# A change to a kernel

A Trainium2 kernel in Tile. Each change is traced through the code before it is run; then its result is given, and at the end why.

## The inputs

From the reference program:

~~~python
kernel_name = 'mk_adj_resnorm_d4_adj_256_9939f9'
~~~

The reference program's inputs, by name, type and shape:

~~~text
x: float32 [3327, 256]
adj: int32 [3327, 3327]
L0_gnn_Wq: float32 [128, 256]
L0_gnn_Wk: float32 [128, 256]
L1_gnn_W: float32 [256, 256]
L1_gnn_a: float32 [512, 1]
L2_gnn_Wq: float32 [256, 256]
L2_gnn_bq: float32 [256]
L2_gnn_Wk: float32 [256, 256]
L2_gnn_bk: float32 [256]
L2_gnn_Wv: float32 [256, 256]
L2_gnn_bv: float32 [256]
L3_gnn_W0: float32 [256, 256]
L3_gnn_W1: float32 [256, 256]
L3_gnn_a1: float32 [512, 1]
L3_gnn_W2: float32 [256, 256]
L3_gnn_a2: float32 [512, 1]
L3_gnn_W3: float32 [256, 256]
L3_gnn_a3: float32 [512, 1]
~~~

## The kernel

This version passes the check below. Parts that the changes do not touch are left out, as marked.

~~~python
from collections import deque
from contextlib import ExitStack
import concourse.bass as bass
import concourse.tile as tile
from concourse import bass_isa, mybir
from concourse._compat import with_exitstack
F32 = mybir.dt.float32
I32 = mybir.dt.int32
U8 = mybir.dt.uint8
U16 = mybir.dt.uint16
BF16 = mybir.dt.bfloat16
AF = mybir.ActivationFunctionType
ALU = mybir.AluOpType
AX = mybir.AxisListType
PSUM = bass.MemoryType.PSUM
DRAM = bass.MemoryType.DRAM
P = 128
D = 256
H = 128
LA = 2
CH = 512
ALPHA = 0.01
BETA = 1.0 - ALPHA
# ... lines 24 to 28 left out
def gnn_stack(ctx: ExitStack, tc: tile.TileContext, a: dict, N: int, out: bass.AP):
    nc = tc.nc
    NT = (N + P - 1) // P
    NP = NT * P
    NB = (NP + CH - 1) // CH
    LASTP = N - (NT - 1) * P
    assert LASTP == P - 1
    def bw(b):
        return min(CH, NP - b * CH)
    def tiles_of(b):
        return range(4 * b, min(4 * b + 4, NT))
    const = ctx.enter_context(tc.tile_pool(name="const", bufs=1))
    big = ctx.enter_context(tc.tile_pool(name="big", bufs=1))
    wts = ctx.enter_context(tc.tile_pool(name="wts", bufs=1))
    cols = ctx.enter_context(tc.tile_pool(name="cols", bufs=2))
    mpool = ctx.enter_context(tc.tile_pool(name="mpool", bufs=2))
    work = ctx.enter_context(tc.tile_pool(name="work", bufs=2))
# ... lines 46 to 48 left out
    def bank(name):
        return ps_b.tile([P, CH], F32, tag="pb", name=name)
# ... lines 51 to 55 left out
    ones = const.tile([P, P], F32, name="ones")
    nc.vector.memset(ones, 1.0)
    turned = bank("turned")
    for _ in range(8):
        nc.tensor.matmul(turned[:, :P], ones, ones, start=True, stop=True)
    count = work.tile([P, D], F32, tag="ejunk", name="count", bufs=2)[:, :P]
# ... lines 62 to 69 left out
    part = work.tile([P, D], F32, tag="ejunk", name="part", bufs=2)[:, :P]
    nc.vector.memset(part, 1.0 / (4 * P))
    for k in range(4):
        nc.tensor.matmul(turned[:, :P], count, part, start=(k == 0), stop=(k == 3))
    ident = const.tile([P, P], F32, name="ident")
    nc.vector.tensor_tensor(ident, turned[:, :P], count, ALU.is_equal)
    V = [
# ... lines 77 to 83 stand in the diff
    t_d = {
        k: [dram.tile([P, 4 * H + 1], F32, name=f"t{k}_d{p}") for p in range(NT // 2)]
        for k in ("0", "2", "3a", "3b", "3c")
# ... lines 87 to 91 left out
    def load(name, shape, src, pool=wts, tag=None):
        t = pool.tile(shape, F32, tag=tag or name, name=name)
        nc.sync.dma_start(t, src)
        return t
    def load_w(name, pool=wts, tag=None):
        src = a[name].rearrange("(h p) n -> p h n", p=P)
        return load("w_" + name, [P, 2, a[name].shape[1]], src, pool, tag)
    def load_unused(name):
        t = FT[NB - 1][:, :, D:]
# ... lines 101 to 103 left out
    def rsqrt(dst, v, n, eng=nc.vector, tag="rs"):
        g = cols.tile([P, n], I32, tag=tag + "_g", name="rs_g")
        eng.tensor_scalar(g, v.bitcast(I32), -0.5, MAGIC, ALU.mult, ALU.add)
        y = g.bitcast(F32)
        vh = cols.tile([P, n], F32, tag=tag + "_v", name="rs_v")
        eng.tensor_scalar(vh, v, -0.5 * 0.375**3, None, ALU.mult)
        def step(out, q, c, f):
            if eng is nc.vector:
                eng.scalar_tensor_tensor(out, q, c, f, ALU.add, ALU.mult)
            else:
                h = cols.tile([P, n], F32, tag=tag + "_h", name="rs_h")
                eng.tensor_scalar(h, q, c, None, ALU.add)
                eng.tensor_tensor(out, h, f, ALU.mult)
        q = cols.tile([P, n], F32, tag=tag + "_q", name="rs_q")
        eng.tensor_tensor(q, y, y, ALU.mult)
        eng.tensor_tensor(q, q, v, ALU.mult)
# ... lines 120 to 124 left out
        eng.tensor_tensor(q, z, z, ALU.mult)
        eng.tensor_tensor(q, q, vh, ALU.mult)
# ... lines 127 to 139 left out
    def gat_rows(key, wt, v):
        c = wts.tile([P, 4], F32, tag="wa", name="wa")
        nc.scalar.copy(
# ... lines 143 to 148 stand in the diff
        rt = wts.tile([4, P], F32, tag="rt", name="rt")
        nc.scalar.copy(rt, pr[:4, :P])
        nc.sync.dma_start(a_d[key].rearrange("o (c n) -> (o c) n", n=P), rt)
        tag = {"3b": "row_1", "3c": "row_3a"}.get(key, "row_" + key)
        r = wts.tile([P, 2, D], F32, tag=tag, name="row_" + key)
        nc.sync.dma_start(
            r.rearrange("p i n -> p (i n)"),
# ... lines 156 to 161 stand in the diff
        w["1"] = load_w("l1_w")
        wt = load_unused("l1_wt")
        v = load_a("1")
        yield
        yield from gat_rows("1", wt, v)
    def setup2():
        wq = load_w("l2_wq", wts, "scratch1")
        wk = load_w("l2_wk", wts, "scratch2")
        bq = load("bq", [P, 2], a["l2_bq"])
        w["v"] = load_w("l2_wvt")
        bv = wts.tile([P, D], F32, tag="bv", name="bv")
# ... lines 173 to 185 left out
        G = wts.tile([P, 2, D], F32, tag="G", name="G")
        nc.scalar.copy(G.rearrange("p s d -> p (s d)"), pg)
# ... lines 188 to 198 left out
        u = wts.tile([P, 2], F32, tag="u", name="u")
        nc.scalar.copy(u, pu[:, :2])
        w["G"], w["u"] = G, u
    def setup3a():
        w0t = load_w("l3_w0t", wts, "scratch1")
        w1 = load_w("l3_w1", wts, "scratch2")
# ... lines 205 to 217 left out
        w01 = wts.tile([P, 2, D], F32, tag="w01", name="w01")
        nc.scalar.copy(w01.rearrange("p s d -> p (s d)"), pw)
        w["3a"] = w01
        yield
        c = wts.tile([P, 4], F32, tag="w1a", name="w1a")
        nc.scalar.copy(c, times(w1t, v))
        yield
        yield from gat_rows("3a", w0t, c)
    def setup3(key, n, tag):
        w[key] = load_w(f"l3_w{n}", wts, tag)
        wt = load_w(f"l3_w{n}t", wts, "scratch1")
# ... lines 229 to 236 left out
    def load_xT(g):
        wd = bw(g)
        xT = work.tile([P, 2, CH], F32, tag="x4k", name="xT", bufs=2)
        src = a["xT"].rearrange("(h p) n -> p h n", p=P)
        if g == 0:
            for q, c in ((nc.scalar, 0), (nc.sync, D)):
                q.dma_start(xT[:, :, c : c + D], src[:, :, c : c + D])
        else:
            nc.sync.dma_start(xT[:, :, :wd], src[:, :, g * CH : g * CH + wd])
        xTs[g] = xT
    def load_x(g):
# ... lines 248 to 253 stand in the diff
    def keys0(g):
        wd, n = bw(g), len(tiles_of(g))
        xT = xTs[g]
# ... lines 257 to 264 left out
        sq = work.tile([P, CH], F32, tag="u", name="qsq", bufs=2)
        nc.scalar.activation(sq[:, :wd], pm[:, :wd], AF.Square)
        nc.scalar.copy(FT[g][:, 0, :wd], pm[:, :wd])
        yield
        pn = bank("pn0") if g > 0 else ps_o.tile([P, D + 1], F32, tag="po", name="pn0")
        for k in range(n):
            nc.tensor.matmul(
                pn[:, k : k + 1], sq[:, k * P : (k + 1) * P], ones[:, :1], start=True, stop=True
# ... lines 273 to 279 left out
        else:
            nc.scalar.copy(v[:, :n], pn[:, :n])
            lengths(rq[:, 4 * g : 4 * g + n], v[:, :n], n)
    def queries0(g):
        wd, n = bw(g), len(tiles_of(g))
        xT = xTs[g]
        ss = cols.tile([P, 4], F32, tag="kss", name="kss")
        kr = FT[g][:, 1, :].rearrange("p (k h) -> p k h", h=H)
        banks = [bank("pk") for _ in range(2 if g == 0 else 1)]
# ... lines 289 to 298 left out
        if g > 0:
            nc.scalar.copy(FT[g][:, 1, :wd], banks[0][:, :wd])
            yield
        src = [
# ... lines 303 to 321 left out
        for k in range(n):
# ... lines 323 to 326 left out
            else:
                nc.scalar.mul(kr[:, k, :], src[k], rk[:, k : k + 1])
# ... lines 329 to 332 left out
        nc.scalar.copy(FT[g][:, 1, :wd], pt[:, :wd])
    masks = {}
    def new_mask(b):
        return mpool.tile([P, NT * CH], U8, tag="mask", name="mask")
    def mask(b, j, n=1):
        wd = bw(b)
# ... lines 339 to 345 left out
    adj_order = deque((b, j) for b in range(NB) for j in range(0, NT, 2))
    def load_adj():
# ... lines 348 to 350 left out
        wd = bw(b)
        st = work.tile([P, 2 * CH], I32, tag="stage", name="stage", bufs=4)
        src = a["adj_a"][b] if wd == CH else a["adj_z"]
        nc.sync.dma_start(st[:, : 2 * wd], src[:, j * wd : (j + 2) * wd])
        stages[b, j] = st
    def take_adj(b, j):
        wd = bw(b)
# ... lines 358 to 360 left out
        else:
            t_ = work.tile([P, 2 * CH], BF16, tag="a", name="pos", bufs=4)
            nc.scalar.activation(t_[:, : 2 * wd], st, AF.Relu)
            nc.scalar.activation(mask(b, j, 2), t_[:, : 2 * wd], AF.Sign)
    def add_adj(b, j):
        wd = bw(b)
        st = stages.pop((b, j))[:, : 2 * wd]
        if j == 0:
            acc = work.tile([P, CH], I32, tag="u", name="acc", bufs=2)
            adj_sum[b] = acc[:, :wd]
            nc.vector.tensor_tensor(adj_sum[b], st[:, :wd], st[:, wd:], ALU.add)
        else:
            acc = adj_sum[b]
            for h in range(2):
                nc.vector.tensor_tensor(
                    acc, acc, st[:, h * wd : (h + 1) * wd], ALU.add
                )
    anyadj = {}
# ... lines 379 to 385 stand in the diff
        pa = bank("pasum")
        for k in range(n):
            nc.tensor.transpose(
                pa[:, k * P : (k + 1) * P], af[:, k * P : (k + 1) * P], ident
            )
        am = cols.tile([P, 4], F32, tag="am0", name="am0")
        nc.vector.tensor_reduce(
            am[:, :n], pa[:, :wd].rearrange("p (k q) -> p k q", q=P), AX.X, ALU.add
        )
        nc.vector.tensor_scalar(am[:, :n], am[:, :n], 0.0, 0.5, ALU.is_gt, ALU.mult)
# ... lines 396 to 402 stand in the diff
        return e
    def weights0(b, j):
        wd = bw(b)
# ... lines 406 to 413 left out
        nc.tensor.matmul(
            ps[:, :wd],
            FT[j // 4][:, 0, (j % 4) * P : (j % 4 + 1) * P],
            FT[b][:, 1, :wd],
            start=True,
# ... lines 419 to 425 stand in the diff
            nc.scalar.activation(t_[:, c], ps[:, c], AF.Exp, scale=rq[:, j : j + 1])
            nc.vector.scalar_tensor_tensor(
                e[:, c], t_[:, c], 0.0, mask(b, j)[:, c], ALU.add, ALU.mult
# ... lines 429 to 433 left out
    def block2(b):
        wd = bw(b)
        g = work.tile([P, 2, CH], F32, tag="x4k", name="gT", bufs=2)
        for o in range(2):
            pm = bank("pgq")
            for h in range(2):
                nc.tensor.matmul(
                    pm[:, :wd],
                    w["G"][:, h, o * P : (o + 1) * P],
                    FT[b][:, h, :wd],
# ... lines 444 to 446 left out
            nc.scalar.activation(
                g[:, o, :wd], pm[:, :wd], AF.Identity, bias=w["u"][:, o : o + 1]
# ... lines 449 to 451 left out
        nc.vector.tensor_reduce(
            gm, g[:, :, :wd], AX.X, ALU.max, apply_absolute_value=True
        )
        nc.vector.tensor_tensor(gm, gm, gm, ALU.mult)
# ... lines 456 to 459 left out
        nc.tensor.matmul(pn[:, :1], ones, g1, start=True, stop=True)
# ... lines 461 to 465 left out
        nc.vector.tensor_tensor(off, off, n2, ALU.mult)
        nc.vector.tensor_scalar(off, off, -1.0, 80.0, ALU.mult, ALU.add)
        nc.vector.tensor_scalar(off, off, 0.0, None, ALU.min)
        gq[b] = g, off
        if 0 < b < NB - 1:
# ... lines 471 to 502 left out
    def sum_keys(p):
        a11, a12, a21, a22 = keys_of(p)
        if KPAIRS[p] is None:
            s1, s2, s3, s4 = wsum
        else:
# ... lines 508 to 511 left out
            s1, s2, s3, s4 = (x[:, i, :] for i in range(4))
# ... lines 513 to 517 left out
    def pair_weights(b, p):
# ... lines 519 to 522 left out
        s1, s2, s3, s4 = ksum[p]
        add = ALU.add
        x = [work.tile([P, CH], F32, tag="a", name="ex2", bufs=4) for _ in range(2)]
        c12, c22 = (t[:, D:] for t in x)
        def two(*pairs):
            ps = bank("ps2")
            for i, (l, r) in enumerate(pairs):
# ... lines 530 to 538 left out
        def weights(k):
            nc.scalar.activation(x[k], x[k], AF.Exp, bias=off, scale=1.0 / D**0.5)
            return masked(b, 2 * p + k, x[k])
        m12 = two((a11, b11), (a12, b21))
        m67 = two((s2, t2), (s3, t3))
        nc.scalar.copy(c22, m12[:, :D])
# ... lines 545 to 548 left out
        m45 = two((a22, t4), (s1, t1))
# ... lines 550 to 553 left out
        m3 = two((s4, b22))
        nc.vector.tensor_tensor(c12, c12, m3[:, :D], add)
        yield weights(0)
    def weights2(b, j):
        wd = bw(b)
        g, off = gq[b]
        ps = bank("ps")
        for h in range(2):
            nc.tensor.matmul(
                ps[:, :wd],
                FT[j // 4][:, h, (j % 4) * P : (j % 4 + 1) * P],
                g[:, h, :wd],
                start=(h == 0),
                stop=(h == 1),
            )
        t_ = work.tile([P, CH], F32, tag="a", name="ex", bufs=4)
        nc.scalar.activation(
# ... lines 571 to 579 stand in the diff
            self.rh = cols.tile([P, NT], F32, tag="rh", name="rh")
            self.nrh = cols.tile([P, NT], F32, tag="nrh", name="nrh")
            self.u = {}
        def scores(self, t, x):
            for i in range(2):
                jk = work.tile([P, D], F32, tag="ejunk", name="ejunk", bufs=2)
                nc.vector.tensor_tensor_reduce(
# ... lines 587 to 591 left out
                    ALU.mult,
                    ALU.add,
                    self.sd[:, i, t : t + 1],
                )
# ... lines 596 to 615 stand in the diff
                self.th[:, lo:hi], d, AF.Exp, bias=self.nd, scale=ALPHA
            )
            nc.scalar.activation(self.rh[:, lo:hi], d, AF.Exp, bias=self.nc)
            nc.vector.tensor_scalar(
                self.nrh[:, lo:hi], self.rh[:, lo:hi], -1.0, None, ALU.mult
            )
        def rows(self, b):
            n = len(tiles_of(b))
            pr = bank("psr")
            nc.tensor.transpose(pr[:n, :P], self.sd[:, 0, 4 * b : 4 * b + n], ident)
            r = cols.tile([4, P], F32, tag="srow", name="srow")
            nc.scalar.copy(r[:n], pr[:n, :P])
            nc.sync.dma_start(s_d[b].rearrange("o (k p) -> (o k) p", p=P), r[:n])
        def block(self, b):
            wd = bw(b)
            u = work.tile([P, CH], F32, tag="u", name="u", bufs=2)
            nc.sync.dma_start(
                u[:, :wd], s_d[b].rearrange("o n -> (o n)").partition_broadcast(P)
            )
# ... lines 635 to 641 stand in the diff
            wd = bw(b)
            t_ = work.tile([P, CH], F32, tag="a", name="re", bufs=4)
            nc.scalar.activation(
                t_[:, :wd],
                self.u[b][:, :wd],
                AF.Relu,
# ... lines 648 to 657 stand in the diff
                self.rh[:, j : j + 1],
                mask(b, j),
                ALU.add,
                ALU.mult,
            )
            return e
# ... lines 664 to 672 stand in the diff
    def combine(key, p, v, e=None):
        b1, b2 = v[2 * p], v[2 * p + 1]
        b11, b12, b21, b22 = b1[:, H:D], b1[:, :H], b2[:, H:D], b2[:, :H]
        if (key, p) in kept or key == "0":
# ... lines 677 to 679 left out
        if (key, p) in kept:
            tsums[kept[key, p], p] = t
        t1, t2, t3, t4 = (t[:, c : c + H] for c in (0, H + 1, 2 * H + 1, 3 * H + 1))
        if e is None:
            nc.gpsimd.memset(t[:, H : H + 1], 1.0)
            nc.vector.tensor_tensor(t1, b12, b11, ALU.subtract)
            nc.vector.tensor_tensor(t3, b22, b12, ALU.subtract)
        else:
            one = t[:, H : H + 1]
            nc.vector.tensor_scalar(one, e[:, :1], 0.0, None, ALU.is_ge)
            nc.vector.scalar_tensor_tensor(t1, b12, one, b11, ALU.mult, ALU.subtract)
            nc.vector.scalar_tensor_tensor(t3, b22, one, b12, ALU.mult, ALU.subtract)
        nc.vector.tensor_tensor(t2, b22, t1, ALU.subtract)
        nc.vector.tensor_tensor(t4, t2, b21, ALU.subtract)
        nc.sync.dma_start(t_d[key][p], t)
    def fetch_tsum(key, b, p):
# ... lines 696 to 705 stand in the diff
        nc.vector.tensor_tensor(s1, e21, e22, ALU.add)
        nc.vector.tensor_tensor(s2, s1, e11, ALU.subtract)
        nc.vector.tensor_tensor(s4, e12, s2, ALU.subtract)
        return e11, e12, e22, s1, s2, s3, s4
    def places(pos, b):
# ... lines 711 to 720 left out
        return {
            k: [(g, pos[g][:, c : c + n]) for g, c, n in v[: bw(b) // D]]
            for k, v in m.items()
        }
    def products(pos, b, p, es, v):
        e11, e12, e22, s1, s2, s3, s4 = es
        t = tsums.pop((b, p))
        b1, b2 = v[2 * p], v[2 * p + 1]
        where = places(pos, b)
        todo = []
        x = {1: e11, 2: e12, 3: s4, 4: e22, 5: s1, 6: s2, 7: s3}
# ... lines 732 to 743 left out
        ):
            if i < len(where[k]):
                g, o = where[k][i]
                todo.append((g, o, x[k][:, i * P : (i + 1) * P], y[k]))
        banks = [t[0] for t in todo]
        for i, (g, o, x, y) in enumerate(todo):
# ... lines 750 to 756 left out
    def joined(pos, b, c):
# ... lines 758 to 768 left out
        add, sub = ALU.add, ALU.subtract
        z = cols.tile([P, 4], F32, tag="zc", name="zs")
        nc.scalar.copy(c22, both(1))
        def sums(k):
            v = pos[{1: 0, 5: 2}[k]][:, {1: 0, 5: o}[k] :]
# ... lines 774 to 788 left out
    def turn(x4, n, out, steps=3):
        half = "p k (n t) -> p t k n"
        pl = work.tile([P, 4, 2, D], U16, tag="x4k", name="planes", bufs=2)
        for t in range(2):
            nc.scalar.copy(pl[:, :n, t, :], x4[:, :n, :].bitcast(U16).rearrange(half, t=2)[:, t])
# ... lines 794 to 798 left out
        for _ in range(steps):
# ... lines 800 to 804 left out
    def turn_steps(L, b):
        if L.key == "1":
            return 5 if b == NB - 2 else 3
        return (9 if L.key == "3c" else 7) if b == NB - 2 else 4
    wsum = [
        FT[NB - 1][:, i // 2, D + (i % 2) * H : D + (i % 2 + 1) * H] for i in range(4)
    ]
    def sum_weights(wt):
        b11, b12, b21, b22 = (wt[:, h, o * H : (o + 1) * H] for h in range(2) for o in range(2))
        t1, t2, t3, t4 = wsum
        nc.vector.tensor_tensor(t1, b12, b11, ALU.subtract)
        nc.vector.tensor_tensor(t3, b22, b12, ALU.subtract)
        nc.vector.tensor_tensor(t2, b22, t1, ALU.subtract)
        nc.vector.tensor_tensor(t4, t2, b21, ALU.subtract)
    def projected4(pT4, wt, c4):
# ... lines 820 to 827 stand in the diff
        nc.vector.tensor_tensor(s4, a12, s2, sub)
        yield
        b11, b12, b21, b22 = (wt[:, h, o * H : (o + 1) * H] for h in range(2) for o in range(2))
# ... lines 831 to 833 left out
        def two(*pairs):
            pm = bank("pproj")
            for i, (l, r) in enumerate(pairs):
# ... lines 837 to 847 left out
        m6, m7 = two((s2, t2), (s3, t3))
        yield
        nc.scalar.copy(c22, m1)
# ... lines 851 to 853 left out
        m5, m4 = two((s1, t1), (a22, t4))
# ... lines 855 to 858 left out
        m3, _ = two((s4, b22))
        yield
        nc.vector.tensor_tensor(c12, c12, m3, add)
    class Sum:
        def __init__(self):
            self.acc = cols.tile([P, D], F32, tag="xsum", name="xsum")
            nc.gpsimd.memset(self.acc, 0.0)
        def add(self, t, x):
            r = LASTP if t == NT - 1 else P
            nc.vector.tensor_tensor(self.acc[:r], self.acc[:r], x[:r], ALU.add)
        def close(self, v):
            pm = bank("pmean")
            nc.tensor.matmul(pm[:, :D], ones, self.acc, start=True, stop=True)
            row = work.tile([P, D], F32, tag="mrow", name="mrow", bufs=1)
            nc.scalar.mul(row, pm[:, :D], 1.0 / N)
            nc.sync.dma_start(v[P - 1 : P, :D], row[P - 1 : P, :])
    def finish(L, b, pos):
# ... lines 876 to 878 left out
        wd = bw(b)
# ... lines 880 to 885 left out
        def follow(ks, vals):
            for k in ks:
# ... lines 888 to 891 left out
                if L.gat_next is not None:
                    L.gat_next.scores(ts_[k], vals[k])
        if L.key == "0":
            am = anyadj.pop(b)[:, :n]
            if strassen(L, b):
                y4 = work.tile([P, 4, D], F32, tag="x4k", name="y4", bufs=2)
                z_ = joined(pos, b, y4)
                nc.vector.tensor_scalar(z_, z_, TINY, None, ALU.max)
            else:
                z_ = cols.tile([P, 4], F32, tag="zc", name="zc")
                for k in range(n):
                    nc.vector.tensor_scalar(
                        z_[:, k : k + 1], pos[k][:, D : D + 1], TINY, None, ALU.max
# ... lines 905 to 907 left out
            nc.vector.tensor_tensor(c1[:, :n], c1[:, :n], am, ALU.mult)
            for k in range(n):
                if strassen(L, b):
                    y = y4[:, k, :]
                    nc.scalar.mul(y, y, c1[:, k : k + 1])
                else:
                    y = work.tile([P, D], F32, tag="y", name="y", bufs=6)
                    nc.scalar.mul(y, pos[k][:, :D], c1[:, k : k + 1])
                ys.append(y)
# ... lines 917 to 920 left out
            nc.vector.tensor_scalar(c2[:, :n], am, -1.0, 2.0, ALU.mult, ALU.add)
            for k, t in enumerate(ts_):
                nc.vector.scalar_tensor_tensor(
                    ys[k], cur[t][:, :D], c2[:, k : k + 1], ys[k], ALU.mult, ALU.add
# ... lines 925 to 930 left out
            nc.scalar.copy(lone[:n], pl[:n, :P])
# ... lines 932 to 937 left out
            )
            for k in range(n):
                stats(k)
# ... lines 941 to 953 stand in the diff
                    nc.vector.tensor_scalar(
# ... lines 955 to 961 stand in the diff
                for k, t in enumerate(ts_):
                    nc.sync.dma_start(xr[k], x_d[L.key][t])
            else:
                xr = [cur[t][:, :D] for t in ts_]
            yield
            es, pTs = {}, {}
            if L.key != "2":
                pT4 = work.tile([P, 4, 2, P], F32, tag="x4k", name="pT4", bufs=2)
                yield from turn(
                    p4,
# ... lines 972 to 978 left out
                if L.key == "1" and b < NB - 2:
                    c4 = work.tile([P, 4, D], F32, tag="x4k", name="c4", bufs=2)
                    yield from projected4(pT4, w[L.w], c4)
            def projected(k):
                if L.key == "2":
                    src = p4[:, k, :]
                elif L.key == "1" and b < NB - 2:
                    src = c4[:, k, :]
                else:
                    pm = bank("pproj")
                    pT = pTs.pop(k)
# ... lines 990 to 996 left out
                        )
                    src = pm[:, :D]
                e = work.tile([P, D], F32, tag="elu_e", name="elu_e", bufs=2)
# ... lines 1000 to 1006 stand in the diff
                        y, src, 0.0, xr[k], ALU.max, ALU.add
                    )
                es[k] = e
                ys.append(y)
            def activated(k):
                e, y = es.pop(k), ys[k]
# ... lines 1013 to 1018 left out
            for p in range(n + 2):
                if p >= 2:
                    activated(p - 2)
                    if b == NB - 2:
                        yield
                    if L.hidden and p % 2 and b < NB - 1:
# ... lines 1025 to 1029 left out
        if not L.hidden:
# ... lines 1031 to 1040 left out
            for k, t in enumerate(ts_):
                nc.vector.tensor_scalar(
# ... lines 1043 to 1046 left out
                    ALU.subtract,
                    ALU.mult,
# ... lines 1049 to 1052 left out
                elif L.key in ("1", "2"):
# ... lines 1054 to 1059 left out
            if L.key == "1":
# ... lines 1061 to 1068 left out
                for k, t in enumerate(ts_):
                    pm = bank("pv")
                    for h in range(2):
                        nc.tensor.matmul(
                            pm[:, :D],
                            FT[b][:, h, k * P : (k + 1) * P],
# ... lines 1075 to 1079 left out
                    if k % 2:
                        yield
                        if b < NB - 1:
                            combine("2", t // 2, nxt)
                dsts = [nxt[t][:, :D] for t in ts_]
            for k in range(0, n, 2):
                follow((k, k + 1), dsts)
                yield
                if L.key == "2" and b < NB - 1:
                    combine("3a", (ts_[0] + k) // 2, nxt)
        if L.gat_next is not None:
            if b == NB - 2:
# ... lines 1092 to 1099 left out
            else:
                for _ in range(3):
                    yield
            L.gat_next.rows(b)
        if b == NB - 1:
# ... lines 1105 to 1112 left out
            if L.gat_next is not None:
                L.gat_next.keys(ts_[0], NT)
    def fetch_last():
        x2 = work.tile([P, 2, D], F32, tag="stage", name="x2", bufs=4)
        for k, t in enumerate(tiles_of(NB - 1)):
            nc.sync.dma_start(x2[:, k, :], x_d["3c"][t])
        return x2
    def row_sums(po, ri):
        nc.vector.tensor_scalar(ri, po, TINY, None, ALU.max)
        nc.vector.reciprocal(ri, ri)
    def finish_last(po, x2, k):
        t = tiles_of(NB - 1)[k]
# ... lines 1125 to 1132 stand in the diff
            yield
        else:
            ri = rlast
# ... lines 1136 to 1138 left out
        for h in range(2):
# ... lines 1140 to 1142 left out
            else:
                pt = po[h][:, :P]
            (nc.vector.tensor_copy if h == 0 else nc.scalar.copy)(pT[h], pt)
# ... lines 1146 to 1154 left out
        nc.vector.tensor_scalar(y, pm[:, :D], ri, 0.0, ALU.mult, ALU.max)
        e = work.tile([P, D], F32, tag="elu_e", name="elu_e", bufs=2)
        nc.scalar.activation(e, pm[:, :D], AF.Exp, scale=ri)
# ... lines 1158 to 1168 left out
        nc.vector.tensor_scalar(
            g, v[:, 0:1].bitcast(I32), -0.5, MAGIC, ALU.mult, ALU.add
# ... lines 1171 to 1173 left out
        nc.vector.scalar_tensor_tensor(z[0], r, v[:, 0:1], r, ALU.mult, ALU.mult)
        nc.vector.tensor_scalar(v[:, 1:2], v[:, 0:1], -0.5 * 0.375**3, None, ALU.mult)
        nc.vector.scalar_tensor_tensor(z[1], z[0], -10.0 / 3.0, z[0], ALU.add, ALU.mult)
        nc.vector.scalar_tensor_tensor(z[2], z[1], 5.0, r, ALU.add, ALU.mult)
        nc.vector.scalar_tensor_tensor(z[3], z[2], v[:, 1:2], z[2], ALU.mult, ALU.mult)
        nc.vector.scalar_tensor_tensor(z[4], z[3], 1.5 * 0.375, z[2], ALU.add, ALU.mult)
# ... lines 1180 to 1182 left out
        nc.vector.tensor_scalar(o, y, st[:, 0:1], r, ALU.subtract, ALU.mult)
        nc.sync.dma_start(out[t * P : t * P + q, :], o[:q])
    class Layer:
        def __init__(self, i, key, gat=False, hidden=False):
            self.i, self.key, self.is_gat, self.hidden = i, key, gat, hidden
            self.w = key
            self.gat = self.gat_next = self.sum = None
            self.late = []
    layers = [
        Layer(0, "0"),
        Layer(1, "1", gat=True),
        Layer(2, "2"),
        Layer(3, "3a", gat=True, hidden=True),
        Layer(4, "3b", gat=True, hidden=True),
        Layer(5, "3c", gat=True),
    ]
    pending = deque()
    def advance():
        while pending:
            try:
                next(pending[0])
                return
            except StopIteration:
                pending.popleft()
    def ahead(L, b):
        if L.is_gat:
            yield from L.gat.block(b)
        elif L.key == "2":
            yield from block2(b)
    steps = [(L, b, j) for L in layers for b in range(NB) for j in range(NT)]
    made = deque()
    pairs = {}
    def make(s):
        if s >= len(steps):
            return
        L, b, j = steps[s]
        make_weights(L, b, j)
# ... lines 1220 to 1225 stand in the diff
        if by_pairs(L, b, j // 2):
            made.append(next(pairs[b, j - j % 2]))
            if j % 2:
                e1, e2 = made.pop(), made.pop()
                made.append(None)
                made.append(sums(b, e1, e2))
# ... lines 1232 to 1237 stand in the diff
                e2, e1 = made.pop(), made.pop()
                made.append(None)
                made.append(sums(b, e1, e2))
# ... lines 1241 to 1257 left out
    prep = iter(())
    kprep = iter(())
    gate = [None]
# ... lines 1261 to 1267 stand in the diff
        nonlocal upto
        while upto < n:
            make(upto)
            upto += 1
    for s, (L, b, j) in enumerate(steps):
        last = L.key == "3c"
        end = last and b == NB - 1
        if last and b == NB - 2 and j > 10:
            extra += 1
        first = L.key == "0" and b == 0
        if j == 0:
            wo, no = (CH, 4) if strassen(L, b) else (D + 1, len(tiles_of(b)))
            pos = [
                ps_o.tile([P, wo], F32, tag="po", name="po") for _ in range(3 if end else no)
            ]
        if first:
            if j == 0:
                load_x(1)
                load_xT(2)
            elif j % 4 == 2 and j < 20:
# ... lines 1288 to 1294 stand in the diff
                if j == 1:
                    next(q1, None)
            elif j == 2 or j % 4 == 1 and j < 18:
# ... lines 1298 to 1301 left out
        if L.key == "0" and b < NB - 1:
            at = 10 if b == 0 else 3
            if j == at:
                load_xT(b + 1)
            elif j == at + 3:
                kprep = queries0(b + 1)
# ... lines 1308 to 1314 stand in the diff
            for i in (h, h + 1):
                for o in range(2 if k else 1):
                    e = made[i][:, k * P : (k + 1) * P]
                    nc.tensor.matmul(
                        pos[1 + o][:, :P] if k else pos[0],
# ... lines 1320 to 1326 left out
            if j == 9:
                esum = work.tile([P, D], F32, tag="ejunk", name="esum", bufs=2)[:, :P]
                nc.vector.tensor_tensor(esum, made[0][:, P:D], made[1][:, P:D], ALU.add)
            elif 9 < j < 22:
                for i in (2 * j - 18, 2 * j - 17):
                    nc.vector.tensor_tensor(esum, esum, made[i][:, P:D], ALU.add)
# ... lines 1333 to 1338 stand in the diff
                ends.append(finish_last(pos[0], xm, 0))
            if ends:
# ... lines 1341 to 1352 stand in the diff
                    e[:, k * P : (k + 1) * P],
                    V[L.i % 2][i],
                    start=(i == 0),
                    stop=(i == NT - 1),
                )
        elif j % 2:
            products(pos, b, j // 2, es, V[L.i % 2])
        if s == 3:
            start.__exit__(None, None, None)
        if L.key == "0" and j == NT - 1 - LA:
            asum = sum_adj(b)
            next(asum)
        elif L.key == "0" and j == NT - 1:
            next(asum, None)
        if first and 9 <= j < 18:
            combine("0", j - 6, V[0], es)
        elif first and 20 <= j < 24:
            combine("0", (j - 21) % (NT // 2), V[0], es)
        advance()
        if L.key == "0" and b < NB - 1:
            if j == 8:
                masks[b + 1] = new_mask(b + 1)
        elif j == 8 and not (last and b == NB - 1):
            nb = (b + 1) % NB
# ... lines 1377 to 1380 left out
        if L.key == "2" and (b, j) == (NB - 1, 0):
            setup = setup3("3b", 2, "w_l0_wqk")
        if b >= 1 and j % 3 == 1:
            next(setup, None)
# ... lines 1385 to 1391 stand in the diff
            sum_keys(KSTEPS[b * NT + j])
        if L.key == "2" and (b, j) == (0, 3):
            sum_queries(0)
        if j == (25 if L.key == "1" else 22) and not end:
            while pending:
                advance()
        if nl is not None and nl.key != "0":
            if j == begin:
                pre = ahead(nl, nb)
            if j >= begin:
                next(pre, None)
        if j == NT - 1:
            if b == 0 and not last:
                nl = layers[L.i + 1]
                L.sum = Sum()
                if nl.is_gat:
# ... lines 1408 to 1410 left out
                    nl.gat = Gat(nl.key)
                    L.gat_next = nl.gat
            if end:
                pending.append(finish_last(pos[1:], xm, 1))
            else:
                pending.append(finish(L, b, pos))
            advance()
    while pending:
        advance()
def kernel(**inputs):
# ... lines 1421 to 1425 left out
    NT = (N + P - 1) // P
    NP = NT * P
# ... lines 1428 to 1431 left out
    nf = NP // CH
# ... lines 1433 to 1436 left out
    arrays = {
        "x": x,
        "xT": x.T,
        "adj_a": blocks(adj[:, : nf * CH], nf, CH),
        "adj_z": blocks(adj[:, nf * CH :], 1, NP - nf * CH)[0],
# ... lines 1442 to 1474 left out
~~~

## The check

Each version is built for the chip and then run in the instruction-level simulator with its race detector on. The run must end, and the outputs must be finite and agree with the reference within bounds. A version can fail by a data race, a semaphore race, a deadlock, NaN or inf, wrong values, a read of memory that it has not written, or a refusal by the build. The simulator fills memory that was never written with NaN and refuses most reads of bytes that still belong to an earlier tile. Tile gives a tile its slot at its first write; tiles of one tag take their slots in the order in which the code first writes them, while other ready work may be reordered; a deadlock over slots is found when the kernel is built.

## Change 1, to the kernel above

~~~diff
--- before.py
+++ after.py
@@ -77,7 +77,9 @@
         [big.tile([P, D + 1], F32, name=f"v{i}_{t}") for t in range(NT)]
         for i in range(2)
     ]
-    FT = [big.tile([P, 2, CH], F32, name=f"ft{g}") for g in range(NB)]
+    FTA = big.tile([P, NB, 2, CH], F32, name="ft")
+    FT = [FTA[:, g] for g in range(NB)]
+    QUADS = [FTA[:, 2 * r : 2 * r + 2].rearrange("p g h c -> p (g h) c") for r in range(3)]
     mask_d = [dram.tile([P, NT * bw(b)], U8, name=f"mask_d{b}") for b in range(NB)]
     s_d = [dram.tile([1, bw(b)], F32, name=f"s_d{b}") for b in range(NB)]
     a_d = {k: dram.tile([1, 4 * P], F32, name=f"a_d{k}") for k in ("1", "3a", "3b", "3c")}
@@ -143,6 +145,7 @@
             c.rearrange("p (i f) -> p f i", i=2),
             times(wt, v).rearrange("p (f i) -> p f i", i=2),
         )
+        nc.scalar.mul(c[:, :2], c[:, :2], -1.0)
         yield
         pr = bank("prt")
         nc.tensor.transpose(pr[:4, :P], c, ident)
@@ -156,6 +159,12 @@
             a_d[key].rearrange("o n -> (o n)").partition_broadcast(P),
         )
         w["row_" + key] = r
+        if key in ("3b", "3c"):
+            k = wts.tile([P, 2], F32, tag="k_" + key, name="k_" + key)
+            nc.vector.tensor_reduce(k, r, AX.X, ALU.add)
+            nc.vector.tensor_tensor(k[:, 0:1], k[:, 1:2], k[:, 0:1], ALU.subtract)
+            nc.vector.tensor_scalar(k[:, 1:2], k[:, 0:1], BETA, None, ALU.mult)
+            w["k_" + key] = k
     def load_a(key):
         return load("a_" + key, [P, 4], a["a_" + key])
     def setup1():
@@ -248,6 +257,8 @@
         for t in tiles_of(g):
             nc.sync.dma_start(V[0][t][:, :D], a["x"][t * P : (t + 1) * P, :])
     rq = const.tile([P, NT], F32, name="rq")
+    less = const.tile([P, 1], F32, name="less")
+    nc.gpsimd.memset(less, -1.0)
     def lengths(dst, v, n, eng=nc.vector, tag="rs"):
         eng.tensor_scalar(v, v, COS_EPS * COS_EPS, None, ALU.max)
         rsqrt(dst, v, n, eng, tag)
@@ -379,7 +390,7 @@
     def sum_adj(b):
         wd = bw(b)
         acc = adj_sum.pop(b)
-        af = work.tile([P, CH], F32, tag="e", name="af", bufs=5)
+        af = work.tile([P, CH], F32, tag="e", name="af", bufs=9)
         nc.vector.tensor_copy(af[:, :wd], acc)
         n = len(tiles_of(b))
         yield
@@ -396,7 +407,7 @@
         anyadj[b] = am
     def masked(b, j, t_):
         wd = bw(b)
-        e = work.tile([P, CH], F32, tag="e", name="e", bufs=5)
+        e = work.tile([P, CH], F32, tag="e", name="e", bufs=9)
         nc.vector.scalar_tensor_tensor(
             e[:, :wd], t_[:, :wd], 0.0, mask(b, j), ALU.add, ALU.mult
         )
@@ -419,7 +430,7 @@
             stop=True,
         )
         t_ = work.tile([P, CH], F32, tag="a", name="ex", bufs=4)
-        e = work.tile([P, CH], F32, tag="e", name="e", bufs=5)
+        e = work.tile([P, CH], F32, tag="e", name="e", bufs=9)
         n = 2 if (b, j) == (0, 0) else 1
         for h in range(n):
             c = slice(h * wd // n, (h + 1) * wd // n)
@@ -571,9 +582,13 @@
             t_[:, :wd], ps[:, :wd], AF.Exp, bias=off, scale=1.0 / D**0.5
         )
         return masked(b, j, t_)
+    def quad(i, b, j):
+        return QUADS[((i * NB + b) * 7 + j // 4) % 3]
     class Gat:
         def __init__(self, key):
             self.last = key == "3c"
+            self.quads = ("3a", "3b", "3c").index(key) + 1 if key != "1" else 0
+            self.k = w.get("k_" + key)
             self.row = w["row_" + key]
             self.sd = cols.tile([P, 2, NT], F32, tag="sd", name="sd")
             self.th = cols.tile([P, NT], F32, tag="th", name="th")
@@ -596,20 +611,20 @@
         def shift(self, n):
             mx = cols.tile([P, 2], F32, tag="mx", name="mx")
             nc.vector.tensor_reduce(mx, self.sd[:, :, :n], AX.X, ALU.max)
-            lo = cols.tile([P, 1], F32, tag="lo", name="lo")
-            nc.vector.tensor_reduce(lo, self.sd[:, 0, :n], AX.X, ALU.min)
-            nc.vector.tensor_scalar(mx[:, 0:1], lo, -1.0, None, ALU.mult)
             am = cols.tile([P, 2], F32, tag="am", name="am")
             nc.gpsimd.partition_all_reduce(am, mx, P, bass_isa.ReduceOp.max)
             self.nd = cols.tile([P, 1], F32, tag="nd", name="nd")
             self.nc = cols.tile([P, 1], F32, tag="ncs", name="ncs")
             self.ub = cols.tile([P, 1], F32, tag="ub", name="ub")
-            nc.vector.tensor_tensor(self.nc, am[:, 1:2], am[:, 0:1], ALU.subtract)
+            low, top = am[:, 0:1], am[:, 1:2]
+            k = 0.0 if self.k is None else self.k[:, 0:1]
+            bk = 0.0 if self.k is None else self.k[:, 1:2]
+            stt = nc.vector.scalar_tensor_tensor
+            stt(self.nc, top, k, low, ALU.subtract, ALU.subtract)
             nc.vector.tensor_scalar(self.nc, self.nc, BETA, 0.0, ALU.mult, ALU.min)
-            nc.vector.tensor_tensor(self.nc, self.nc, am[:, 1:2], ALU.subtract)
-            nc.vector.tensor_scalar(self.nc, self.nc, 60.0, None, ALU.add)
-            nc.vector.tensor_scalar(self.ub, am[:, 0:1], -BETA, None, ALU.mult)
-            nc.vector.tensor_tensor(self.nd, self.nc, self.ub, ALU.subtract)
+            stt(self.nc, self.nc, 60.0, top, ALU.add, ALU.subtract)
+            nc.vector.tensor_scalar(self.ub, low, -BETA, None, ALU.mult)
+            stt(self.nd, self.nc, bk, self.ub, ALU.add, ALU.subtract)
         def keys(self, lo, hi):
             d = self.sd[:, 1, lo:hi]
             nc.scalar.activation(
@@ -635,7 +650,7 @@
             for _ in range(6):
                 yield
             nc.scalar.activation(
-                u[:, :wd], u[:, :wd], AF.Exp, bias=self.ub, scale=-BETA
+                u[:, :wd], u[:, :wd], AF.Exp, bias=self.ub, scale=BETA
             )
             self.u[b] = u
         def weights(self, b, j):
@@ -648,10 +663,12 @@
                 bias=self.nrh[:, j : j + 1],
                 scale=self.th[:, j : j + 1],
             )
-            if self.last and b == NB - 1:
+            if self.quads and b < NB - 1:
+                e = quad(self.quads, b, j)[:, j % 4, :]
+            elif self.last and b == NB - 1:
                 e = V[0][j]
             else:
-                e = work.tile([P, CH], F32, tag="e", name="e", bufs=5)
+                e = work.tile([P, CH], F32, tag="e", name="e", bufs=9)
             nc.vector.scalar_tensor_tensor(
                 e[:, :wd],
                 t_[:, :wd],
@@ -664,9 +681,11 @@
     def strassen(L, b):
         if L.key == "0":
             return 0 < b < NB - 1
-        if L.key == "3c":
+        if deep(L):
             return b < NB - 1
-        return L.key != "1"
+        return L.key == "2"
+    def deep(L):
+        return L.i > 2
     tsums = {}
     kept = {("0", 0): 1, ("0", 1): 1, ("0", 2): 1}
     kept.update({(key, NT // 2 - 1): 0 for key in ("2", "3a", "3b", "3c")})
@@ -696,10 +715,23 @@
         t = work.tile([P, 4 * H + 1], F32, tag="tsum", name="tsums", bufs=3)
         nc.sync.dma_start(t, t_d[key][p])
         tsums[b, p] = t
+    def two_slots(name):
+        return [work.tile([P, 2, D], F32, tag="e", name=name, bufs=9) for _ in range(2)]
+    def quad_sums(v):
+        e11, e21, e12, e22 = (
+            v[:, :, k, h * D : (h + 1) * D] for k in range(2) for h in range(2)
+        )
+        s3, s1, s2, s4 = (
+            work.tile([P, 2, D], F32, tag="e", name="qsum", bufs=9) for _ in range(4)
+        )
+        nc.vector.tensor_tensor(s3, e11, e21, ALU.subtract)
+        nc.vector.tensor_tensor(s1, e21, e22, ALU.add)
+        nc.vector.tensor_tensor(s2, s1, e11, ALU.subtract)
+        nc.vector.tensor_tensor(s4, e12, s2, ALU.subtract)
+        return [tuple(x[:, a] for x in (e11, e12, e22, s1, s2, s3, s4)) for a in range(2)]
     def sums(b, e1, e2):
         hw = bw(b) // 2
-        x = work.tile([P, 4, D], F32, tag="acc", name="ssum", bufs=2)
-        s1, s2, s3, s4 = (x[:, i, :hw] for i in range(4))
+        s3, s1, s2, s4 = (x[:, i, :hw] for x in two_slots("ssum") for i in range(2))
         e11, e21 = e1[:, :hw], e1[:, hw : 2 * hw]
         e12, e22 = e2[:, :hw], e2[:, hw : 2 * hw]
         nc.vector.tensor_tensor(s3, e11, e21, ALU.subtract)
@@ -820,8 +852,11 @@
         add, sub = ALU.add, ALU.subtract
         av = pT4.rearrange("p (a k) h q -> p a k h q", k=2)
         a11, a12, a21, a22 = (av[:, :, k, h, :] for k in range(2) for h in range(2))
-        x = work.tile([P, 4, D], F32, tag="acc", name="psums", bufs=2)
-        s1, s2, s3, s4 = (x[:, i, :].rearrange("p (a q) -> p a q", a=2) for i in range(4))
+        s3, s1, s2, s4 = (
+            x[:, i, :].rearrange("p (a q) -> p a q", a=2)
+            for x in two_slots("psums")
+            for i in range(2)
+        )
         nc.vector.tensor_tensor(s3, a11, a21, sub)
         nc.vector.tensor_tensor(s1, a21, a22, add)
         nc.vector.tensor_tensor(s2, s1, a11, sub)
@@ -941,13 +976,18 @@
                 if k % 2:
                     yield
         else:
+            def normed(out, src, r):
+                if L.key in ("3b", "3c"):
+                    nc.scalar.activation(out, src, AF.Identity, bias=less, scale=r)
+                else:
+                    nc.scalar.mul(out, src, r)
             p4 = work.tile([P, 4, D], F32, tag="stage", name="p4", bufs=4)
             if strassen(L, b):
                 z = joined(pos, b, p4)
                 nc.vector.tensor_scalar(z, z, TINY, None, ALU.max)
                 nc.vector.reciprocal(z, z)
                 for k in range(n):
-                    nc.scalar.mul(p4[:, k, :], p4[:, k, :], z[:, k : k + 1])
+                    normed(p4[:, k, :], p4[:, k, :], z[:, k : k + 1])
             else:
                 for k, t in enumerate(ts_):
                     ri = cols.tile([P, 1], F32, tag="ri", name="ri", bufs=4)
@@ -955,7 +995,7 @@
                         ri, pos[k][:, D : D + 1], TINY, None, ALU.max
                     )
                     nc.vector.reciprocal(ri, ri)
-                    nc.scalar.mul(p4[:, k, :], pos[k][:, :D], ri)
+                    normed(p4[:, k, :], pos[k][:, :D], ri)
             if L.key in x_d:
                 x4 = work.tile([P, 4, D], F32, tag="stage", name="x4", bufs=4)
                 xr = [x4[:, k, :] for k in range(4)]
@@ -1000,7 +1040,7 @@
                 nc.scalar.activation(e, src, AF.Exp)
                 if L.hidden:
                     y = work.tile([P, D], F32, tag="y", name="z", bufs=6)
-                    nc.vector.tensor_scalar(y, src, 0.0, -1.0, ALU.max, ALU.add)
+                    nc.scalar.activation(y, src, AF.Relu)
                 else:
                     y = work.tile([P, D], F32, tag="y", name="y", bufs=6)
                     nc.vector.scalar_tensor_tensor(
@@ -1125,8 +1165,11 @@
         q = LASTP if t == NT - 1 else P
         if k == 0:
             p = work.tile([P, D], F32, tag="y", name="plast", bufs=6)
-            nc.vector.tensor_copy(p[:, :H], po[:, :H])
-            nc.scalar.copy(p[:, H:], po[:, H:D])
+            z = cols.tile([P, 2], F32, tag="zlast", name="zlast")
+            nc.vector.tensor_copy(z[:, 0:1], po[:, D : D + 1])
+            nc.vector.tensor_scalar(z[:, 1:2], z[:, 0:1], -1.0, None, ALU.mult)
+            nc.vector.tensor_scalar(p[:, :H], po[:, :H], z[:, 0:1], None, ALU.subtract)
+            nc.scalar.activation(p[:, H:], po[:, H:D], AF.Identity, bias=z[:, 1:2])
             ri = cols.tile([P, 1], F32, tag="ri2", name="ri2")
             row_sums(po[:, D : D + 1], ri)
             yield
@@ -1220,6 +1263,9 @@
         if j % 2 and by_pairs(L, b, (j + 1) // 2):
             pairs[b, j + 1] = pair_weights(b, (j + 1) // 2)
             next(pairs[b, j + 1])
+    cells = {}
+    def in_quad(b, j):
+        return j < NT - 2 and (b > 0 or j > 3)
     def make_weights(L, b, j):
         if strassen(L, b) and j % 2 == 0 and kept.get((L.key, j // 2)) != b:
             fetch_tsum(L.key, b, j // 2)
@@ -1232,6 +1278,13 @@
         else:
             if L.is_gat:
                 made.append(L.gat.weights(b, j))
+                if deep(L) and strassen(L, b) and in_quad(b, j):
+                    made[-1] = cells.setdefault((L.i, b, j // 2), []) if j % 2 else None
+                    if j % 4 == 3:
+                        v = quad(L.gat.quads, b, j).rearrange("p (a k) c -> p a k c", k=2)
+                        for a_, x in enumerate(quad_sums(v)):
+                            cells.pop((L.i, b, j // 2 - 1 + a_)).extend(x)
+                    return
             else:
                 made.append((weights0 if L.key == "0" else weights2)(b, j))
             if strassen(L, b) and j % 2:
@@ -1261,7 +1314,6 @@
     setup = setups()
     pre = iter(())
     upto = LA
-    held = []
     extra = 0
     ends = deque()
     def make_to(n):
@@ -1288,7 +1340,15 @@
                 load_x((j + 6) // 4)
             elif j % 4 == 3 and j < 16:
                 load_xT((j + 9) // 4)
-        make_to(s + LA + 1 + extra)
+        ahead_of = s + LA + 1
+        if deep(L):
+            ahead_of += 4 if b else min(4, j // 3)
+            if b == 0 and pending:
+                ahead_of = max(s + LA + 1, min(ahead_of, L.i * NB * NT + NT - 2))
+            if not last:
+                end_of = (L.i + 1) * NB * NT
+                ahead_of = max(s + LA + 1, min(ahead_of, end_of))
+        make_to(ahead_of + extra)
         if first:
             if j < 2:
                 next(q1)
@@ -1308,7 +1368,7 @@
             if j >= at + 3:
                 next(kprep, None)
         es = None if end else made.popleft()
-        if es is not None:
+        if es is not None and L.i == 0:
             gate[0] = es[0] if isinstance(es, tuple) else es
         if end:
             k, h = divmod(2 * j, NT)
@@ -1333,6 +1393,12 @@
             elif j == 23:
                 pn = bank("pnlast")
                 nc.tensor.matmul(pn[:, :1], esum, ones[:, :1], start=True, stop=True)
+                eneg = work.tile([P, D], F32, tag="ejunk", name="eneg", bufs=2)[:, :P]
+                nc.vector.tensor_scalar(eneg, esum, -1.0, None, ALU.mult)
+                for o in range(2):
+                    nc.tensor.matmul(
+                        pos[1 + o][:, :P], ones, eneg, start=False, stop=False
+                    )
                 rlast = cols.tile([P, 1], F32, tag="ri3", name="ri3")
                 row_sums(pn[:, :1], rlast)
             if j == NT // 2 - 1:
@@ -1341,12 +1407,6 @@
                 next(ends[0], None)
         elif not strassen(L, b):
             todo = [(es, j, k) for k in range(len(pos))]
-            if L.key in ("3b", "3c") and b == 0:
-                if j < 2:
-                    held.append(todo.pop())
-                elif j == 2:
-                    todo[3:3] = held
-                    held = []
             for e, i, k in todo:
                 nc.tensor.matmul(
                     pos[k],
@@ -1385,7 +1445,9 @@
         nl, nb = (L, b + 1)
         if nb == NB:
             nl, nb = (None if last else layers[L.i + 1]), 0
-        begin = 2 if last and b == NB - 2 else 14
+        begin = 14
+        if deep(L) and b < NB - 1:
+            begin = 2 if last and b == NB - 2 else 10
         if L.key == "1" and (b, j) == (0, 22):
             sum_weights(w[L.w])
         if L.key == "2" and b * NT + j in KSTEPS:
~~~

### Trace

1. Hunks in order.
- FT becomes views of one tile FTA [P, NB, 2, CH]; QUADS are three [P, 4, CH] views of groups 0 to 5.
- gat_rows negates `c[:, :2]`; for 3b and 3c a [P, 2] tile `k_` holds row sums.
- const `less` = -1.
- Tag "e" goes from 5 to 9 slots (af, masked, weights0, Gat.weights); ssum, psums and the new qsum move into it, and the printed "acc" tiles go.
- `quad()`; Gat gets `quads` and `k`; shift is rewritten; block's scale becomes +BETA; Gat.weights may write a quad.
- strassen becomes false for 3a and 3b at the last b.
- quad_sums, `normed`, Relu for hidden y, finish_last's subtraction, `cells`/`in_quad`, longer lookahead, `gate` limited to layer 0, `eneg` matmuls, `held` removed, `begin` 10.

2. Sizes. N is left out, but the input `x: float32 [3327, 256]` and `assert LASTP == P - 1` fit N = 3327, hence NT = 26, NB = 7 and bw(6) = 256. The factor 7 in `quad` equals ceil(26/4). FTA takes 7·2·512·4 = 28672 B, as seven FT tiles did. Tag "e" grows by 4·2048 = 8192 B, and the printed "acc" held 2·4096 = 8192 B. If no unprinted line uses "acc", the pool is level; the new columns are tiny.

3. Does a quad destroy live FT data? Layers 3a to 3c do not use FT groups 0 to 5 as features in the printed lines. The readers are weights2 and block2, layer 2 only, and make runs in `steps` order, so every weights2 is traced before the first 3a quad write. `load_unused` and `wsum` live in FT[NB - 1], group 6, outside QUADS (groups 0–5). Tile orders the WAR on FTA. Closed.

4. Is a quad overwritten before its products? At b > 0, step j makes up to j+6, and (j+6)//4 ≤ j//4 + 2, so three quads suffice. Across blocks, j = 25 makes next j = 5: indices 6, 7, 8. With `extra` (3c, b = 5), extra = j-10, so step j reaches 2j-4: j = 12 reaches 20 (quad 5, current 3); j = 14 reaches 24, quad 6, the same memory as quad 3, slot 0, which held j = 12. Its products were traced at step 13. j = 15 makes 25 into slot 1, which held 13, also consumed. Steps after 25 go to V[0]. Closed.

5. Is a cell filled before it is popped? For j = 5 the list is appended empty, and `.extend(x)` comes with j = 7. Step 5 calls make_to with at least s+3, making 7, before `made.popleft()`. Keys: j = 5 gives 2, j = 7 gives 3, and `j // 2 - 1 + a_` gives 2 and 3. b = 0, j ≤ 3 and j = 24, 25 take the old pair path, where e1 and e2 are quad views [P, 512]. quad_sums' order e11, e21, e12, e22 (k outer, h inner) matches `sums`, and the tuple has the seven entries products unpacks.

6. Slots of "e". Layer 0 Strassen uses 4 per pair: at step 25, pair (24,25) 4 + af 1 + next pair 4 = 9, which fits. In deep layers, qsum is 4 per quad. At step 19, make 25 wants 2 ssum slots with quads 4 and 5 holding 8: 10 against 9. Is that a cycle? The second ssum tile waits for quad 4's tiles, released by the products of step 19. Those need e, qsum already written, tsum 9 and pos, none of them after ssum. Ready matmuls may be scheduled meanwhile, so it stalls and moves on. Step 23 of 3a, b = 5: qsum 4 + ssum 2 + e 4 = 10, the same argument. psums in layer 1: 3 e + 2.

7. "tsum" has 3 slots, and lookahead now asks for pairs j/2 to j/2+3, four. The fourth fetch waits for products at j+1, which rest on earlier fetches. Combines come later in tag order; products of block b+1 need pos evacuated by joined, which shows no tsum use. No cycle found.

8. Keys before weights. Tiles 24 and 25 of a new layer get th/rh at the end of the previous finish(b = 6). In b = 0 with `pending`, make_to is capped at `L.i * NB * NT + NT - 2`, so index 23 is last, except through s+LA+1, the old rate. finish at b = 6 shows no extra yield in the non-Strassen arm. Queries: begin = 10 gives u at step 16 after six yields; next-block weights start at step 20. For 3c, b = 5, begin 2 gives u at step 8 and weights at 15. Masks for nb are handled at j == 8.

9. Sign. Row i = 0 occupies c columns 0 and 1, so sd[:, 0] = -S0. max(-S0) is the old -min; block uses exp(ub + BETA·(-S0)), the old value. `rows` only carries it.

10. Offset. Hidden y = relu + min(exp, 1) gives elu + 1 if the unprinted `activated` is unchanged. The weighted average over its own row sum gains exactly 1, which `normed` removes in 3b and 3c; the mean row also gains 1. Scores: k[:, 0] = K1 - (-K0) = K, the total. The needed ratio is nd - nc + ub = BETA·K, and `stt(self.nd, self.nc, bk, self.ub, ALU.add, ALU.subtract)` gives it. nc uses top - K - low, the true extreme score sum. Over the n tiles that `shift` reduces, the largest th·u exponent is 60 - βE + β·min(E, 0) ≤ 60, so no overflow there. `w["k_" + key]` is set with no yield after `w["row_" + key]`, which Gat already required. 3c's residual comes from x_d, without the offset.

11. Last block. k = 0: po minus the row sum, before scaling. k = 1: ones.T @ eneg adds -sum(e) for every feature. esum gets i = 0, 1 at j = 9 and 24, 25 at j = 21, complete at 23. pos[1 + o] opened at j = 13 (k = 1, h = 0) and ends at j = 25, so start=False adds onto set bits, as the Trainium skill's PSUM page says of a matmul without first_mm. eneg and esum take the two "ejunk" slots.

12. Non-Strassen b = 6 in 3a and 3b reads V's column D. Layers 0 and 1 read it in V[0] and V[1], and printed results write `[:, :D]`. V[0] as e storage comes only in 3c. `held` was dead: 3b and 3c at b = 0 are Strassen before and after.

13. Operands: Identity with bias [P, 1] and scale [P, 1] is legal, since the ScalarE page of the Trainium skill allows per-partition pointers for both. The gpsimd memset is on SBUF. tensor_reduce of r [P, 2, D] to [P, 2] is along the free dimension.

14. Weighing. No certain fault appears. The riskiest access is 3c's make of j = 24 into quad 3 at step 14, closed by products at step 13; next are the ten-for-nine slot stalls, closed because the releasing products need nothing behind them. Residual risk lies in unprinted "acc" users and scheduler slot handling. The forecast is a pass.

Verdict before the run: it passes the check (chance of passing: 82 in 100).

### Result

The version passed the check. It also gave the right result on a Trainium2 chip.

## Why change 1 passed

A near version read memory that it had not written, or went out of bounds:

~~~text
RuntimeError: Attempt to read data for sbuf tensor nrh_13178 (id: 2936) accessed memory that's potentially conflicting with
  - nrh_1212 (line 596, id: 271)
~~~

From that version to this one:

~~~diff
--- before.py
+++ after.py
@@ -1344,4 +1344,6 @@
         if deep(L):
             ahead_of += 4 if b else min(4, j // 3)
+            if b == 0 and pending:
+                ahead_of = max(s + LA + 1, min(ahead_of, L.i * NB * NT + NT - 2))
             if not last:
                 end_of = (L.i + 1) * NB * NT
~~~

The easiest place to break is the longer lookahead in block 0 of a deep layer. `Gat.weights` reads `self.nrh[:, j : j + 1]`. In the printed code, columns 24 and 25 of it are written only by `L.gat_next.keys(ts_[0], NT)`, at the end of the previous layer's pending `finish` for b = NB - 1.

Without the cap, step j makes weights through j + 2 + min(4, j // 3), so index 24 is made at step 18 (18 + 2 + 4). If `finish` is still pending then, the read is traced before its writer. Tile by itself orders a read only after writes already traced, so it finds the bytes of an older `nrh` in one of the two slots of tag `nrh` in the `cols` pool. The message says this: `nrh_13178` conflicts with `nrh_1212`. It does not give the column or step, so index 24 at step 18 is likely.

The line `ahead_of = max(s + LA + 1, min(ahead_of, L.i * NB * NT + NT - 2))`, under `b == 0 and pending`, stops at index 23. Index 24 can then come only at step 22, the old lookahead's time, or once `pending` is empty. The deciding rule, that the producer is traced before its reader, comes from the code and the message.

The trace in hindsight. The forecast was right. Step 8 decided it: it quotes the cap and the last safe index 23. It never counted that the uncapped rate reaches 24 at step 18, and it leaned on "the old rate" and on `finish` lines left out. Step 14 ranked the quad reuse as riskiest instead.

Step 7 is false: "lookahead now asks for pairs j/2 to j/2+3, four". With `extra` in 3c, b = 5, step 14 reaches index 24, so pairs 7 to 12, six. Step 6 and the "ten-for-nine slot stalls" of step 14 leave out the same `extra`: there, step 14 makes quad 5's four sum tiles while quads 3 and 4 hold eight, and step 15 asks for two `ssum` tiles before its products, fourteen against nine. Step 3 is also false where it says "The readers are weights2 and block2, layer 2 only": `weights0` and the "pv" matmul in layer 1's `finish` read FT too, harmlessly, since both are traced before the first quad write. The run settles the doubt over slots of "tsum" and "e": the build found no deadlock. Step 2's N = 3327 and the unprinted "acc" users, and step 10's unchanged `activated`, rested on left-out lines.

To carry over. When a change makes a software pipeline run further ahead across a layer boundary, compute the first step at which the new distance reaches per-column data that a pending generator of the previous layer writes, and check that the cap holds until that generator ends.
